# A change to a kernel

A Trainium2 kernel in raw Bass for eight cores. Each change is traced through the code before it is run; then its result is given, and at the end why.

## The inputs

The reference program's inputs, by name, type and shape, before any split over the cores:

~~~text
L0_attn_x: float32 [4, 4096, 1024]
L0_attn_A_ssm: float32 [1024, 16]
L0_attn_B_ssm: float32 [1024, 16]
L0_attn_C_ssm: float32 [1024, 16]
L0_attn_D_ssm: float32 [1024]
L0_attn_scale1: float32 [1024]
L0_attn_scale2: float32 [1024]
L0_attn_w1: float32 [1024, 4096]
L0_attn_b1: float32 [4096]
L0_attn_w2: float32 [4096, 1024]
L0_attn_b2: float32 [1024]
L0_ffn_g_shared: float32 [1024]
L0_ffn_W1_s: float32 [2, 1024, 4096]
L0_ffn_b1_s: float32 [2, 4096]
L0_ffn_W2_s: float32 [2, 4096, 1024]
L0_ffn_b2_s: float32 [2, 1024]
L0_ffn_g_routed: float32 [1024]
L0_ffn_W1_r: float32 [8, 1024, 4096]
L0_ffn_b1_r: float32 [8, 4096]
L0_ffn_W2_r: float32 [8, 4096, 1024]
L0_ffn_b2_r: float32 [8, 1024]
L0_ffn_centroids: float32 [1024, 8]
~~~

## The kernel

This version passes the check below. Parts that the changes do not touch are left out, as marked.

~~~python
import contextlib
import numpy as np
import ml_dtypes
import concourse.bass as bass
import concourse.mybir as mybir
from concourse.bass_utils import run_bass_kernel_spmd
F32 = mybir.dt.float32
BF16 = mybir.dt.bfloat16
AF = mybir.ActivationFunctionType
ALU = mybir.AluOpType
AX = mybir.AxisListType
D = 1024
G = 8
NS = 16
HID = 4096
NH = HID // 128
NER, NES = 8, 2
EPS_LN = 1e-5
EPS_RMS = 1e-6
EPS_FFN = 1.1920929e-7
TT = 512
NCORES = 8
U32 = mybir.dt.uint32
SLOTS = (4, 4, 4, 4, 4, 4, 3, 3, 2, 2, 2, 2, 1, 1, 1)
NI = len(SLOTS)
T0 = [sum(SLOTS[:i]) for i in range(NI + 1)]
NPT = T0[NI]
BT = 512
NSLOT = 8
NCH = 16
BATCH, SEQ = 4, 4096
CL = 16
CB = 64
NG4 = 32
def build_program(NT=4):
    TC = NT * TT
    NC = TC // CL
    NTG = TC // 128
    nc = bass.Bass("TRN2", target_bir_lowering=False)
    dr = {}
    def din(name, shape, dt=F32):
        dr[name] = nc.dram_tensor(name, list(shape), dt, kind="ExternalInput")
    din("x", (TC, D))
    din("xp", (TC, D))
    din("W1a", (NCH * 128, 2048))
    din("W2a", (NCH * 128, 2048))
    din("W1s", (NES * NCH * 128, 2048))
    din("W2s", (NES * NCH * 128, 2048))
    din("W1r", (NER * NCH * 128, 2048))
    din("W2r", (NER * NCH * 128, 2048))
    din("A_c", (128, 2048))
    din("B_c", (128, 2048))
    din("C_c", (128, 2048))
    din("A_t", (128, 128))
    din("B_t", (128, 128))
    din("C_t", (128, 128))
    din("s1_c", (128, 128))
    din("D_c", (128, 128))
    din("DTC", (128, 20))
    din("SHIFT", (128, CL * 128))
    din("SAMEQ", (128, 128))
    din("SAMEJ", (128, 128))
    din("SAMEJB", (128, 128), BF16)
    din("s2_r", (128, G))
    din("gs_r", (128, G))
    din("gr_r", (128, G))
    din("b1a_r", (128, NH))
    din("b1s_r", (128, NES * NH))
    din("b1r_t", (NER * 128, NH))
    din("b2r", (NER, D))
    din("b2a0", (128, D))
    din("b2s0", (128, D))
    din("b2s1", (128, D))
    din("cent_r", (128, G * NER))
    din("IDENT", (128, 128))
    din("ONESBF", (128, 128), BF16)
    din("IDENTB", (128, 128), BF16)
    din("TRI", (128, 128), BF16)
    din("IOTAS", (128, 96))
    out_h = nc.dram_tensor("out", [TC, D], F32, kind="ExternalOutput")
    z_d = nc.dram_tensor("z_d", [TC, D], F32, kind="Internal")
    xs_d = nc.dram_tensor("xs_d", [NPT * 128, D], BF16, kind="Internal")
    y_d = nc.dram_tensor("y_d", [NPT * 128, D], F32, kind="Internal")
    es = contextlib.ExitStack()
    with es:
        def sbt(name, shape, dt=F32):
            return es.enter_context(nc.sbuf_tensor(name, list(shape), dt))
        def sem(name):
            return es.enter_context(nc.semaphore(name))
        XB = sbt("XB", (128, 2 * G * TC))
        BIG = XB[:, 0:G * TC]
        XR = XB[:, G * TC:2 * G * TC]
        MXS = sbt("MXS", (128, 8192))
        SCR = sbt("SCR", (128, 9536))
        COEF = sbt("COEF", (128, 320))
        BIA = sbt("BIA", (128, (1 + NES) * NH))
        B1T = sbt("B1T", (128, 2 * NH))
        B2ROW = sbt("B2ROW", (128, D))
        CENT = sbt("CENT", (128, G * NER))
        IOT = sbt("IOT", (128, 96))
        IDE = sbt("IDE", (128, 128))
        IDB = sbt("IDB", (128, 128), BF16)
        TRI = sbt("TRIB", (128, 128), BF16)
        ONE = sbt("ONE", (128, 128), BF16)
        CONSTV = sbt("CONSTV", (128, 16))
        ps = [es.enter_context(nc.psum_tensor(f"ps{i}", [128, TT], F32))
              for i in range(8)]
        ld_ssm = sem("ld_ssm")
        ld_const = sem("ld_const")
        ld_x = [sem(f"ld_x{i}") for i in range(4)]
        st_z = [sem(f"st_z{i}") for i in range(4)]
        ld_zx = sem("ld_zx")
        ld_b2a = sem("ld_b2a")
        ld_ring = [sem(f"ld_ring{i}") for i in range(NSLOT)]
        ld_b2s = sem("ld_b2s")
        zero_xs = sem("zero_xs")
        put_xs = sem("put_xs")
        ld_xs = sem("ld_xs")
        ld_b1 = [sem("ld_b1_0"), sem("ld_b1_1")]
        ld_b2 = sem("ld_b2")
        st_y = [sem(f"st_y{i}") for i in range(4)]
        ld_y = [sem("ld_y0"), sem("ld_y1")]
        st_out = sem("st_out")
        dve_done = sem("dve_done")
        AT = {}
        act_set = sem("act_set")
        act_tc = sem("act_tc")
        act_sq = sem("act_sq")
        act_st = sem("act_st")
        act_norm = sem("act_norm")
        act_tw = sem("act_tw")
        act_z = sem("act_z")
        act_inv = sem("act_inv")
        act_mb = sem("act_mb")
        act_x = sem("act_x")
        act_st4 = sem("act_st4")
        act_acc = sem("act_acc")
        act_sig = sem("act_sig")
        act_u = sem("act_u")
        act_r = sem("act_r")
        pe_tc = sem("pe_tc")
        pe_sum = sem("pe_sum")
        pe_sq = sem("pe_sq")
        pe_v = sem("pe_v")
        pe_y = sem("pe_y")
        pe_zs = sem("pe_zs")
        pe_mt = sem("pe_mt")
        pe_xt = sem("pe_xt")
        pe_lg = sem("pe_lg")
        pe_cs = sem("pe_cs")
        pe_ut = sem("pe_ut")
        pe_rk = sem("pe_rk")
        pe_u1 = sem("pe_u1")
        pe_u2 = sem("pe_u2")
        pe_tr = sem("pe_tr")
        pe_r1 = sem("pe_r1")
        pe_r2 = sem("pe_r2")
        block = es.enter_context(nc.Block())
        CONSTS = (0.0, 1.0, -0.5, -1.0, EPS_LN, EPS_RMS, EPS_FFN)
        for i, val in enumerate(CONSTS):
            nc.const_aps.register(F32, float(val), CONSTV[:, i:i + 1])
        Vc = MXS[:, 0:2048]
        Tc = MXS[:, 2048:4096]
        Wc = MXS[:, 4096:6144]
        Ac = SCR[:, 0:2048]
        Bc = SCR[:, 2048:4096]
        Cc = SCR[:, 4096:6144]
        (S1C, DC, At, Bt, Ct, T1, T2) = [
            SCR[:, 6144 + 128 * i:6272 + 128 * i] for i in range(7)]
        SHIFT = MXS[:, 6144:8192]
        SAMEQ = SCR[:, 7288:7416]
        SAMEJ = SCR[:, 7416:7544]
        SAMEJB = SCR[:, 7544:7608].bitcast(BF16)
        DTN = SCR[:, 7608:7624]
        DTP = SCR[:, 7624:7625]
        J15 = SCR[:, 7625:7626]
        IS15 = SCR[:, 7626:7627]
        dA16 = SCR[:, 7640:7768]
        KV = SCR[:, 7768:7896]
        (MU, VAR_, VE_, RS_, QV_, NT2) = [
            SCR[:, 7896 + 256 * i:8152 + 256 * i] for i in range(6)]
        AAc = B2ROW[:, 0:256]
        ABc = B2ROW[:, 256:512]
        RR = B2ROW[:, 512:640]
        INV = B2ROW[:, 640:768]
        MS = B2ROW[:, 768:896]
        XBc = XB[:, :].rearrange("p (c g) -> p c g", g=128)
        XRc = XR.rearrange("p (c g) -> p c g", g=128)
        mbf = BIG[:, 0:8192].bitcast(BF16)
        ZER = SCR[:, 8192:9216]
        def sqx(i):
            o = 6144 + (i % 2) * 1024
            return MXS[:, o:o + 1024].bitcast(BF16).rearrange(
                "p (c g) -> p c g", g=32)
        def Te(g):
            o = (g % 16) * 128
            return SCR[:, o:o + 128]
        def We(g):
            o = 6144 + (g % 16) * 128
            return MXS[:, o:o + 128]
        def Ve(g):
            o = 4096 + (g % 8) * 128
            return SCR[:, o:o + 128]
        def Sb(g):
            o = 2048 + (g % 8) * 256
            return SCR[:, o:o + 256]
        def sqz(k):
            o = 5120 + (k % 2) * 256
            return SCR[:, o:o + 256].bitcast(BF16)
        def z4(k):
            return XRc[:, :, 4 * k:4 * k + 4]
        def chunks(h, q, c0, c1):
            o = h * G * TC + c0 * 128
            return XB[q * 16:(q + 1) * 16, o:o + (c1 - c0) * 128].rearrange(
                "p (c g) -> p c g", g=128)
        def rows(t, q, c0, c1):
            return t[c0 * CL:c1 * CL, q * 128:(q + 1) * 128].rearrange(
                "(c j) g -> j c g", j=CL)
        xn_bf = MXS[:, :].bitcast(BF16)
        xn_v = xn_bf.rearrange("p (dg t) -> p dg t", t=TC)
        def cv8(i):
            return COEF[:, 280 + i * G:280 + (i + 1) * G]
        MVB = 8192 + 1208
        R8 = [SCR[:, 8192 + 128 * i:8192 + 128 * (i + 1)] for i in range(7)]
        LG, SG, M1, M2, EX, TQ, CU = R8
        MB = SCR[:, 9088:9152].bitcast(BF16)
        MV = SCR[:, 9152:9184]
        ST6 = SCR[:, 9184:9208]
        C16 = [SCR[:, 9208 + 16 * i:9208 + 16 * (i + 1)] for i in range(16)]
        (VE, RS, NT_, QV, I4, AA, AB, S1, SB, G1, G2, DN, PF, P1F, P2F,
         SM) = C16
        P1U = P1F.bitcast(U32)
        P2U = P2F.bitcast(U32)
        CS8 = SCR[:, 9464:9472]
        NB8 = SCR[:, 9472:9480]
        CB8 = SCR[:, 9480:9488]
        BS8 = SCR[:, 9488:9496]
        EID = SCR[:, 9496:9511]
        IDX = COEF[:, 0:NI * NCH].bitcast(U32)
        BIX = COEF[:, 240:255].bitcast(U32)
        EIX = COEF[:, 255:270].bitcast(U32)
        IO8 = IOT[:, 0:8]
        CI = IOT[:, 23:39]
        SIZE = IOT[:, 40:55]
        BASE = IOT[:, 55:70]
        TIE = IOT[:, 70:78]
        K128 = IOT[:, 78:94]
        def g3(ap, e=8):
            return ap.rearrange("p (g e) -> p g e", e=e)
        def over_e(col, e=8):
            return col.unsqueeze(2).broadcast_to(
                [col.shape[0], col.shape[1], e])
        def over_g(row, g):
            return row.unsqueeze(1).broadcast_to(
                [row.shape[0], g, row.shape[1]])
        OH = XR[:, 14336:14456]
        SW = XR[:, 14456:14576]
        SC_ = XR[:, 14576:14696]
        RST = XR[:, 14696:14816]
        LO15 = XR[:, 14816:14831]
        PA = XR[:, 14848:15088]
        PB = XR[:, 15088:15328]
        PC = XR[:, 15328:15568]
        uh_all = XR[:, 0:8192].bitcast(BF16)
        uh_all = XR[:, 0:8192].bitcast(BF16)
        hR = XR[:, 0:8192].bitcast(BF16)
        hF = XR[:, 0:4096].bitcast(BF16)
        hS = XR[:, 8192:12288].bitcast(BF16)
        xs_sb = XR[:, 12288:14336].bitcast(BF16)
        B2T = XR[:, 12288:13312]
        XT = [XR[:, 8192:9216], XR[:, 9216:10240]]
        ZX = XR[:, 4096:12288]
        xgT = [XR[:, 14336:16384].bitcast(BF16),
               XR[:, 10240:12288].bitcast(BF16)]
        ygat = [[XR[:, (2 * a + b) * 1024:(2 * a + b + 1) * 1024]
                 for b in range(2)] for a in range(2)]
        MEAN = MV.rearrange("p (g c) -> p g c", c=2)[:, :, 0]
        VAR = MV.rearrange("p (g c) -> p g c", c=2)[:, :, 1]
        def uh(tg):
            return uh_all[:, tg * 1024:(tg + 1) * 1024]
        def acc(tg, dmh=None):
            if dmh is None:
                return BIG[:, tg * 1024:(tg + 1) * 1024]
            return BIG[:, tg * 1024 + dmh * 512:tg * 1024 + (dmh + 1) * 512]
        def ystage(s_):
            return XR[:, 8192 + s_ * 512:8192 + (s_ + 1) * 512]
        def ring(j):
            o = (j % NSLOT) * 1024
            return SCR[:, o:o + 1024].bitcast(BF16)
        def ps_bf(i):
            return ps[i][:, :].bitcast(BF16)
        NF = 8
        NU = NF + NES * 8
        NSSM = 13
        NCONST = 11
        DC_N = 40
        @block.vector
        def _(vector):
            n = [0]
            def done(ins, *key):
                ins.then_inc(dve_done, 1)
                n[0] += 1
                if key:
                    AT[key] = n[0]
            def own():
                vector.wait_ge(dve_done, n[0])
            def tt_(out, a, c, op, *key):
                own()
                done(vector.tensor_tensor(out, a, c, op), *key)
            def ts_(out, a, s1, s2, op0, op1, *key):
                own()
                done(vector.tensor_scalar(out, a, s1, s2, op0, op1), *key)
            def stt_(out, a, s, c, op0, op1, *key):
                own()
                done(vector.scalar_tensor_tensor(out, a, s, c, op0, op1),
                     *key)
# ... lines 317 to 347 left out
            for sb in range(4):
# ... lines 349 to 358 left out
                done(vector.reduce_sum(
                    va, ps[b0 + 1][:, :].rearrange("p (c g) -> p c g", g=8),
                    AX.X), "sums", sb)
                ts_(mu, mu, 1.0 / D, None, ALU.mult, ALU.bypass)
                tt_(nt, mu, mu, ALU.mult)
                stt_(va, va, 1.0 / D, nt, ALU.mult, ALU.subtract)
                ts_(ve, va, EPS_LN, None, ALU.add, ALU.bypass, "ve0", sb)
                own()
                done(vector.reciprocal(qv, ve))
# ... lines 368 to 384 left out
            def expand_v(k):
                if k >= 2:
                    vector.wait_ge(pe_v, k - 1)
                o = 4096 + (k % 2) * 512
                done(vector.tensor_tensor(
                    SCR[:, o:o + 512].rearrange("p (g q n) -> p g q n",
                                                q=G, n=NS),
                    gn3(Vc)[:, 4 * k:4 * k + 4, :].unsqueeze(2)
                    .broadcast_to([128, 4, G, NS]),
                    SAMEQ.rearrange("p (q n) -> p q n", n=NS).unsqueeze(1)
                    .broadcast_to([128, 4, G, NS]), ALU.mult), "ve", k)
            def add_y(k):
                vector.wait_ge(pe_y, k + 1)
                done(vector.tensor_tensor(
                    z4(k), z4(k), over_e(RR, 4), ALU.mult))
                own()
                done(vector.tensor_tensor(
                    z4(k), z4(k),
                    ps[4 + k % 3][:, :].rearrange("p (g c) -> p c g", g=4),
                    ALU.add), "z", k)
# ... lines 405 to 428 left out
            for blk in range(17):
                if blk < 16:
                    for c in range(8 * blk, 8 * blk + 2):
                        done(vector.tensor_scalar(
                            mbf[:, c * 128:(c + 1) * 128], XRc[:, c, :],
                            INV[:, c:c + 1], None, ALU.mult, ALU.bypass),
                            "mb", blk)
                if blk > 0:
# ... lines 437 to 491 left out
            done(vector.tensor_copy(CS8, ps[6][:, 0:8]), "cs")
            ts_(VE, VAR, EPS_LN, None, ALU.add, ALU.bypass, "ve")
            own()
            done(vector.reciprocal(QV, VE))
# ... lines 496 to 502 left out
            stt_(AB, MEAN, -1.0, AA, ALU.mult, ALU.mult)
            ts_(S1, RS, 1.0, None, ALU.add, ALU.bypass)
            stt_(SB, MEAN, -1.0, RS, ALU.mult, ALU.mult, "coef4")
            own()
# ... lines 507 to 539 left out
            vector.wait_ge(act_sig, 1)
            ts_(SG, SG, 1.0, None, ALU.add, ALU.bypass)
            own()
            done(vector.reciprocal(SG, SG))
# ... lines 544 to 577 left out
            for i, size in enumerate(SLOTS):
# ... lines 579 to 586 left out
                done(vector.max(TQ[:, 8:16], TQ[:, 0:8]))
                ts_(oh, TQ[:, 0:8], TQ[:, 8:9], None, ALU.is_equal,
                    ALU.bypass)
                stt_(NB8, oh, -float(size), NB8, ALU.mult, ALU.add)
# ... lines 591 to 607 left out
            done(vector.reduce_sum(EID, g3(SW), AX.X))
            stt_(IDX.rearrange("p (b c) -> p b c", c=NCH), over_e(EID, NCH),
                 float(NCH * 128), over_g(CI, NI), ALU.mult, ALU.add)
            ts_(BIX, EID, 128.0, CI[:, 0:1], ALU.mult, ALU.add)
            own()
# ... lines 613 to 637 left out
            def xg_evac(i):
                for tt in range(SLOTS[i]):
                    vector.wait_ge(pe_tr, T0[i] + tt + 1)
                    bank = (4 if i == 0 else 4 - 4 * ((i - 1) % 2)) + tt
                    done(vector.tensor_tensor(
                        xgT[i % 2].rearrange("p (dg t) -> p dg t", t=BT)
                        [:, :, tt * 128:(tt + 1) * 128],
                        ps_bf(bank).rearrange("p (dg t) -> p dg t", t=128),
                        over_e(cv8(4), 128), ALU.mult), "xg", i, tt)
# ... lines 647 to 670 left out
        def _(scalar):
# ... lines 672 to 696 left out
            for sb in range(4):
                c0 = sb * CB
                scalar.wait_ge(ld_x[sb], 128)
                for s_ in range(4):
                    i = 4 * sb + s_
# ... lines 702 to 724 left out
            def expand_tw(b):
# ... lines 726 to 732 left out
                o = (8 * b % 16) * 128
                for src, dst in ((Tc, SCR[:, o:o + 1024]),
                                 (Wc, MXS[:, 6144 + o:7168 + o])):
                    for q in range(G):
                        scalar.activation(
                            dst.rearrange(
                                "p (g q i) -> p g q i", q=G, i=CL)
                            [:, :, q, :],
                            src.rearrange("p (i g) -> p g i", g=128)
                            [:, 8 * b:8 * b + 8, :],
                            AF.Copy, scale=SAMEQ[:, q * CL:q * CL + 1]
                            ).then_inc(act_tw, 1)
            def square_z(k):
                scalar.wait_ge(dve_done, AT[("z", k)])
                if k >= 2:
                    scalar.wait_ge(pe_zs, k - 1)
                scalar.activation(
                    sqz(k).rearrange("p (c g) -> p c g", g=4), z4(k),
                    AF.Square).then_inc(act_z, 1)
# ... lines 752 to 837 left out
        def _(tensor):
# ... lines 839 to 846 left out
            for sb in range(4):
                c0 = sb * CB
                b0 = 2 * (sb % 2)
                tensor.wait_ge(ld_x[sb], 128)
                if sb >= 2:
                    tensor.wait_ge(dve_done, AT[("sums", sb - 2)])
# ... lines 853 to 867 left out
            def to_states(k):
                tensor.wait_ge(dve_done, AT[("ve", k)])
                if k >= 2:
                    tensor.wait_ge(dve_done, AT[("scan", k - 2)])
                for gi in range(4):
                    g = 4 * k + gi
                    ins = tensor.matmul(
                        ps[2 * (k % 2) + gi // 2][:, (gi % 2) * 256:
                                                  (gi % 2 + 1) * 256],
                        Ve(g), XBc[:, :, g], start=True, stop=True)
                ins.then_inc(pe_v, 1)
            def sum_squares(k):
                tensor.wait_ge(act_z, k + 1)
                tensor.matmul(ps[7][:, :], SAMEJB, sqz(k), start=(k == 0),
                              stop=(k == NG4 - 1)).then_inc(pe_zs, 1)
# ... lines 883 to 914 left out
                        ps_bf(4 + blk % 4)[:, c * 128:(c + 1) * 128],
                        mbf[:, (8 * blk + c) * 128:(8 * blk + c + 1) * 128],
                        IDB[:, :])
                ins.then_inc(pe_mt, 1)
            def unit(u):
                hid = hF if u < NF else hS
                for kind in range(2):
                    j = u * 4 + kind
                    tensor.wait_ge(ld_ring[j % NSLOT], 16 * (j // NSLOT + 1))
                    w1c = ring(j)
                    for hs in range(2):
                        for tq in range(NT):
                            l = (kind * 2 + hs) * NT + tq
                            k = u * 16 + l
                            if k >= 4:
                                tensor.wait_ge(act_u, k - 3)
                            if kind == 0 and hs == 0 and u == 0:
                                tensor.wait_ge(dve_done,
                                               AT[("mT", tq * 4 + 3)])
                            if kind == 0 and hs == 0 and u == NF:
                                tensor.wait_ge(dve_done,
                                               AT[("xnT", tq * 4 + 3)])
                            last = None
                            for dg in range(G):
                                last = tensor.matmul(
                                    ps[l % 4][:, :],
                                    w1c[:, dg * 256 + hs * 128:
                                        dg * 256 + (hs + 1) * 128],
                                    xn_bf[:, dg * TC + tq * TT:
                                          dg * TC + (tq + 1) * TT],
                                    start=(dg == 0), stop=(dg == G - 1))
                            last.then_inc(pe_u1, 1)
                if u == NF:
                    tensor.wait_ge(dve_done, AT[("mb",)])
                    tensor.matmul(ps[4][:, 0:128], TRI[:, :], MB,
                                  start=True, stop=True)
                    tensor.matmul(ps[5][:, 0:128], ONE[:, :], MB,
                                  start=True, stop=True).then_inc(pe_rk, 1)
                    tensor.wait_ge(dve_done, AT[("rank",)])
                for dmh in range(2):
                    j = u * 4 + 2 + dmh
                    tensor.wait_ge(ld_ring[j % NSLOT], 16 * (j // NSLOT + 1))
                    w2c = ring(j)
                    for tg in range(NTG):
                        k = u * 32 + dmh * 16 + tg
                        if dmh == 0 and tg % 4 == 0:
                            tensor.wait_ge(act_u, u * 16 + 12 + tg // 4 + 1)
                        if k >= 4:
                            tensor.wait_ge(dve_done, AT[("u2", k - 4)])
                        last = None
                        for hsub in range(4):
                            last = tensor.matmul(
                                ps[4 + k % 4][:, :],
                                hid[:, hsub * TC + tg * 128:
                                    hsub * TC + (tg + 1) * 128],
                                w2c[:, hsub * 512:(hsub + 1) * 512],
                                start=(hsub == 0), stop=(hsub == 3))
                        last.then_inc(pe_u2, 1)
            for u in range(NF):
                unit(u)
            tensor.wait_ge(dve_done, AT[("ones32",)])
            tensor.wait_ge(act_u, NF * 16)
            last = None
            for dg in range(G):
                last = tensor.matmul(ps[6][:, 0:8], EX,
                                     CENT[:, dg * 8:(dg + 1) * 8],
                                     start=(dg == 0), stop=(dg == G - 1))
            last.then_inc(pe_cs, 1)
            def logits(tg):
                tensor.wait_ge(act_x, 2 * tg + 2)
                if tg >= 2:
                    tensor.wait_ge(dve_done, AT[("lgraw", tg - 2)])
                last = None
                for dg in range(G):
                    last = tensor.matmul(
                        ps[4 + tg % 2][:, 0:8],
                        XT[tg % 2][:, dg * 128:(dg + 1) * 128],
                        CENT[:, dg * 8:(dg + 1) * 8],
                        start=(dg == 0), stop=(dg == G - 1))
                last.then_inc(pe_lg, 1)
            for tg in range(NTG):
                b0 = (tg % 2) * 2
                if tg >= 2:
                    tensor.wait_ge(act_x, 2 * (tg - 1))
                for dg in range(G):
                    ins = tensor.transpose(
                        ps[b0 + dg // 4][:, (dg % 4) * 128:
                                         (dg % 4 + 1) * 128],
                        acc(tg)[:, dg * 128:(dg + 1) * 128], IDE[:, :])
                ins.then_inc(pe_xt, 1)
                if tg > 0:
                    logits(tg - 1)
            logits(NTG - 1)
            for tg in range(NTG):
                tensor.wait_ge(dve_done, AT[("uh", tg)])
                if tg >= 2:
                    tensor.wait_ge(dve_done, AT[("xnT", tg - 2)])
                else:
                    tensor.wait_ge(dve_done, AT[("cs",)])
                for dg in range(G):
                    ins = tensor.transpose(
                        ps_bf(6 + tg % 2)[:, dg * 128:(dg + 1) * 128],
                        uh(tg)[:, dg * 128:(dg + 1) * 128], IDB[:, :])
                ins.then_inc(pe_ut, 1)
            for u in range(NF, NU):
                unit(u)
            def transposes(i, bank):
                tensor.wait_ge(ld_xs, 16 * (i + 1))
                for tt in range(SLOTS[i]):
                    for dg in range(G):
                        ins = tensor.transpose(
                            ps_bf(bank + tt)[:, dg * 128:(dg + 1) * 128],
                            xs_sb[:, tt * 1024 + dg * 128:
                                  tt * 1024 + (dg + 1) * 128], IDB[:, :])
                    ins.then_inc(pe_tr, 1)
            tensor.wait_ge(dve_done, AT[("u2", NU * 32 - 1)])
            tensor.wait_ge(act_u, NU * 16)
            transposes(0, 4)
            for i in range(NI):
                base = 4 * (i % 2)
                other = 4 - base
                j0 = NU * 4 + i * 32
                tensor.wait_ge(dve_done, AT[("xg", i, SLOTS[i] - 1)])
                if i > 0:
                    tensor.wait_ge(dve_done, AT[("y", i - 1, 0)])
                for hc in range(NCH):
                    j = j0 + hc
                    tensor.wait_ge(ld_ring[j % NSLOT], 16 * (j // NSLOT + 1))
                    w1c = ring(j)
                    for hs in range(2):
                        hsub = hc * 2 + hs
                        if hsub >= 4:
                            tensor.wait_ge(act_r, i * NH + hsub - 3)
                        last = None
                        for dg in range(G):
                            last = tensor.matmul(
                                ps[base + hsub % 4][:, 0:128 * SLOTS[i]],
                                w1c[:, dg * 256 + hs * 128:
                                    dg * 256 + (hs + 1) * 128],
                                xgT[i % 2][:, dg * BT:
                                           dg * BT + 128 * SLOTS[i]],
                                start=(dg == 0), stop=(dg == G - 1))
                        last.then_inc(pe_r1, 1)
                    if hc == 11 and i + 1 < NI:
                        if i > 0:
                            tensor.wait_ge(dve_done, AT[("y", i - 1, 1)])
                        transposes(i + 1, other)
                if i + 1 < NI:
                    tensor.wait_ge(dve_done, AT[("xg", i + 1, SLOTS[i + 1] - 1)])
                elif i > 0:
                    tensor.wait_ge(dve_done, AT[("y", i - 1, 1)])
                for dmh in range(2):
                    bank = other if dmh == 0 else base
                    if dmh == 1:
                        tensor.wait_ge(act_r, (i + 1) * NH)
                    for h4 in range(8):
                        j = j0 + NCH + dmh * 8 + h4
                        tensor.wait_ge(ld_ring[j % NSLOT],
                                       16 * (j // NSLOT + 1))
                        w2c = ring(j)
                        last = None
                        for hq in range(4):
                            hsub = h4 * 4 + hq
                            if dmh == 0:
                                tensor.wait_ge(act_r, i * NH + hsub + 1)
                            for tt in range(SLOTS[i]):
                                last = tensor.matmul(
                                    ps[bank + tt][:, :],
                                    hR[:, hsub * BT + tt * 128:
                                       hsub * BT + (tt + 1) * 128],
                                    w2c[:, hq * 512:(hq + 1) * 512],
                                    start=(hsub == 0), stop=(hsub == NH - 1))
                        last.then_inc(pe_r2, 1)
        @block.gpsimd
        def _(gpsimd):
            gpsimd.wait_ge(pe_zs, NG4)
            def freed(j):
                if j < NU * 4:
                    u, kind = j // 4, j % 4
                    if kind < 2:
                        gpsimd.wait_ge(pe_u1, u * 16 + (kind + 1) * 8)
                    else:
                        gpsimd.wait_ge(pe_u2, u * 32 + (kind - 1) * 16)
                else:
                    i, kind = (j - NU * 4) // 32, (j - NU * 4) % 32
                    if kind < NCH:
                        gpsimd.wait_ge(pe_r1, i * NH + (kind + 1) * 2)
                    else:
                        gpsimd.wait_ge(pe_r2, i * 16 + kind - NCH + 1)
            def put_rows():
                gpsimd.wait_ge(dve_done, AT[("idx",)])
                gpsimd.wait_ge(zero_xs, 16 * NPT)
                for tg in range(NTG):
                    for pu in (P1U, P2U):
                        gpsimd.indirect_dma_start(
                            out=xs_d[:, :],
                            out_offset=bass.IndirectOffsetOnAxis(
                                ap=pu[:, tg:tg + 1], axis=0),
                            in_=uh(tg), in_offset=None
                            ).then_inc(put_xs, 16)
            for u in range(NU):
                e, c = u // 8, u % 8
                for kind in range(4):
                    j = u * 4 + kind
                    if j >= NSLOT:
                        freed(j - NSLOT)
                    ch = c * 2 + kind if kind < 2 else (kind - 2) * 8 + c
                    if u < NF:
                        src = dr["W1a" if kind < 2 else "W2a"]
                    else:
                        src = dr["W1s" if kind < 2 else "W2s"]
                        ch += (e - 1) * NCH
                    gpsimd.dma_start(out=ring(j),
                                     in_=src[ch * 128:(ch + 1) * 128, :]
                                     ).then_inc(ld_ring[j % NSLOT], 16)
                if u == NF + 2:
                    put_rows()
            for i in range(NI):
                j0 = NU * 4 + i * 32
                if i >= 2:
                    gpsimd.wait_ge(act_r, (i - 1) * NH)
                gpsimd.indirect_dma_start(
                    out=B1T[:, (i % 2) * NH:(i % 2 + 1) * NH],
                    out_offset=None, in_=dr["b1r_t"][:, :],
                    in_offset=bass.IndirectOffsetOnAxis(
                        ap=BIX[:, i:i + 1], axis=0)
                    ).then_inc(ld_b1[i % 2], 16)
                for hc in range(NCH):
                    j = j0 + hc
                    freed(j - NSLOT)
                    gpsimd.indirect_dma_start(
                        out=ring(j), out_offset=None, in_=dr["W1r"][:, :],
                        in_offset=bass.IndirectOffsetOnAxis(
                            ap=IDX[:, i * NCH + hc:i * NCH + hc + 1], axis=0)
                        ).then_inc(ld_ring[j % NSLOT], 16)
                if i == 0:
                    gpsimd.wait_ge(dve_done, AT[("acc0", NTG - 1)])
                else:
                    gpsimd.wait_ge(dve_done, AT[("y", i - 1, 1)])
                gpsimd.indirect_dma_start(
                    out=B2ROW[:, :], out_offset=None, in_=dr["b2r"][:, :],
                    in_offset=bass.IndirectOffsetOnAxis(
                        ap=EIX[:, i:i + 1], axis=0)
                    ).then_inc(ld_b2, 16)
                for kk in range(NCH):
                    j = j0 + NCH + kk
                    freed(j - NSLOT)
                    gpsimd.indirect_dma_start(
                        out=ring(j), out_offset=None, in_=dr["W2r"][:, :],
                        in_offset=bass.IndirectOffsetOnAxis(
                            ap=IDX[:, i * NCH + kk:i * NCH + kk + 1], axis=0)
                        ).then_inc(ld_ring[j % NSLOT], 16)
            for s_ in range(4):
                gpsimd.wait_ge(st_y[s_], 16 * ((2 * NPT + 3 - s_) // 4))
            for tg in range(NTG):
                if tg >= 2:
                    gpsimd.wait_ge(dve_done, AT[("out", tg - 2)])
                for kk, pu in enumerate((P1U, P2U)):
                    gpsimd.indirect_dma_start(
                        out=ygat[tg % 2][kk], out_offset=None,
                        in_=y_d[:, :],
                        in_offset=bass.IndirectOffsetOnAxis(
                            ap=pu[:, tg:tg + 1], axis=0)
                        ).then_inc(ld_y[tg % 2], 16)
        @block.sync
        def _(sync):
            def put_y(i):
                for dmh in range(2):
                    for tt in range(SLOTS[i]):
                        k = 2 * T0[i] + dmh * SLOTS[i] + tt
                        r0 = (T0[i] + tt) * 128
                        sync.wait_ge(dve_done, AT[("y", i, dmh)]
                                     - SLOTS[i] + 1 + tt)
                        sync.dma_start(
                            out=y_d[r0:r0 + 128, dmh * 512:(dmh + 1) * 512],
                            in_=ystage(k % 4)).then_inc(st_y[k % 4], 16)
            for dst, src in [
                    (Ac, dr["A_c"][:, :]),
                    (Bc, dr["B_c"][:, :]),
                    (Cc, dr["C_c"][:, :]),
                    (At, dr["A_t"][:, :]),
                    (Bt, dr["B_t"][:, :]),
                    (Ct, dr["C_t"][:, :]),
                    (S1C, dr["s1_c"][:, :]),
                    (DC, dr["D_c"][:, :]),
                    (SCR[:, 7608:7628], dr["DTC"][:, :]),
                    (SHIFT, dr["SHIFT"][:, :]),
                    (SAMEQ, dr["SAMEQ"][:, :]),
                    (SAMEJ, dr["SAMEJ"][:, :]),
                    (SAMEJB, dr["SAMEJB"][:, :])]:
                sync.dma_start(out=dst, in_=src).then_inc(ld_ssm, 16)
            for sb in range(4):
                src = dr["xp" if sb < 2 else "x"]
                lo = (sb % 2) * CB
                for q in range(G):
                    sync.dma_start(
                        out=chunks(sb // 2, q, lo, lo + CB),
                        in_=rows(src, q, lo, lo + CB)).then_inc(ld_x[sb], 16)
            for dst, src in [
                    (IDE[:, :], dr["IDENT"][:, :]),
                    (IDB[:, :], dr["IDENTB"][:, :]),
                    (TRI[:, :], dr["TRI"][:, :]),
                    (IOT[:, :], dr["IOTAS"][:, :]),
                    (CENT[:, :], dr["cent_r"][:, :]),
                    (ONE[:, :], dr["ONESBF"][:, :]),
                    (cv8(1), dr["s2_r"][:, :]),
                    (cv8(3), dr["gs_r"][:, :]),
                    (cv8(4), dr["gr_r"][:, :]),
                    (BIA[:, 0:NH], dr["b1a_r"][:, :]),
                    (BIA[:, NH:(1 + NES) * NH], dr["b1s_r"][:, :])]:
                sync.dma_start(out=dst, in_=src).then_inc(ld_const, 16)
            sync.wait_ge(dve_done, AT[("z", NG4 - 1)])
            for b in range(4):
                for q in range(G):
                    sync.dma_start(
                        out=rows(z_d, q, 32 * b, 32 * b + 32),
                        in_=chunks(1, q, 32 * b, 32 * b + 32)
                        ).then_inc(st_z[b], 16)
            sync.wait_ge(dve_done, AT[("mT", 15)])
            sync.dma_start(out=B2ROW[:, :], in_=dr["b2a0"][:, :]
                           ).then_inc(ld_b2a, 16)
            for b in range(4):
                sync.wait_ge(st_z[b], 128)
            for b in range(4):
                if b > 0:
                    sync.wait_ge(dve_done, AT[("zx", b + 1)])
                for t, src in ((0, z_d), (1, dr["x"])):
                    sync.dma_start(
                        out=ZX[:, t * 4096:(t + 1) * 4096].rearrange(
                            "p (t d) -> p t d", d=D),
                        in_=src[b * 512:(b + 1) * 512, :].rearrange(
                            "(t p) d -> p t d", p=128)
                        ).then_inc(ld_zx, 16)
                if b == 0:
                    sync.wait_ge(dve_done, AT[("zeros",)])
                    for i in range(NPT):
                        sync.dma_start(
                            out=xs_d[i * 128:(i + 1) * 128, :],
                            in_=ZER[:, 0:512].bitcast(BF16)
                            ).then_inc(zero_xs, 16)
            sync.wait_ge(dve_done, AT[("u2", 31)])
            sync.wait_ge(dve_done, AT[("zx", 5)])
            sync.dma_start(out=B2ROW[:, :], in_=dr["b2s0"][:, :]
                           ).then_inc(ld_b2s, 16)
            sync.dma_start(out=B2T, in_=dr["b2s1"][:, :]
                           ).then_inc(ld_b2s, 16)
            sync.wait_ge(put_xs, 2 * NTG * 16)
            for i in range(NI):
                if i > 0:
                    sync.wait_ge(pe_tr, T0[i])
                else:
                    sync.wait_ge(dve_done, AT[("b2sum",)])
                sync.dma_start(
                    out=xs_sb[:, 0:SLOTS[i] * D].rearrange(
                        "p (t d) -> p t d", d=D),
                    in_=xs_d[T0[i] * 128:T0[i + 1] * 128, :].rearrange(
                        "(t p) d -> p t d", p=128)).then_inc(ld_xs, 16)
                if i > 0:
                    put_y(i - 1)
            put_y(NI - 1)
            sync.wait_ge(st_out, 16 * NTG)
        return nc
def _prep_shared(inp):
    f32 = np.float32
    r = {}
    rs = lambda a: np.ascontiguousarray(a)
    A = np.asarray(inp["L0_attn_A_ssm"], f32)
    B = np.asarray(inp["L0_attn_B_ssm"], f32)
    C = np.asarray(inp["L0_attn_C_ssm"], f32)
    rep = lambda M: rs(np.repeat(M.reshape(G, 128 * NS), CL, axis=0))
    tra = lambda M: rs(M.reshape(G, 128, NS).transpose(0, 2, 1)
                       .reshape(128, 128))
    vecc = lambda v: rs(np.repeat(np.asarray(v, f32).reshape(G, 128), CL,
                                  axis=0))
    r["A_c"], r["B_c"], r["C_c"] = rep(A), rep(B), rep(C)
    r["A_t"], r["B_t"], r["C_t"] = tra(A), tra(B), tra(C)
    r["s1_c"] = vecc(inp["L0_attn_scale1"])
    r["D_c"] = vecc(inp["L0_attn_D_ssm"])
    vec8 = lambda v: rs(np.asarray(v, f32).reshape(G, 128).T)
    r["s2_r"] = vec8(inp["L0_attn_scale2"])
    r["gs_r"] = vec8(inp["L0_ffn_g_shared"])
    r["gr_r"] = vec8(inp["L0_ffn_g_routed"])
    r["b1a_r"] = rs(np.asarray(inp["L0_attn_b1"], f32).reshape(NH, 128).T)
    r["b1s_r"] = rs(np.asarray(inp["L0_ffn_b1_s"], f32)
                    .reshape(NES, NH, 128).transpose(2, 0, 1)
                    .reshape(128, NES * NH))
    r["b1r_t"] = rs(np.asarray(inp["L0_ffn_b1_r"], f32)
                    .reshape(NER, NH, 128).transpose(0, 2, 1)
                    .reshape(NER * 128, NH))
    r["b2r"] = np.asarray(inp["L0_ffn_b2_r"], f32)
    b2s = np.asarray(inp["L0_ffn_b2_s"], f32)
    r["b2s0"] = rs(np.broadcast_to(b2s[0:1], (128, D)))
    r["b2s1"] = rs(np.broadcast_to(b2s[1:2], (128, D)))
    r["b2a0"] = rs(np.broadcast_to(np.asarray(inp["L0_attn_b2"], f32)[None, :],
                                   (128, D)))
    r["cent_r"] = rs(np.asarray(inp["L0_ffn_centroids"], f32)
                     .reshape(G, 128, NER).transpose(1, 0, 2)
                     .reshape(128, G * NER))
    lay1 = lambda a: rs(np.asarray(a, f32).reshape(-1, G, 128, NCH, 256)
                        .transpose(0, 3, 2, 1, 4).reshape(-1, 2048))
    lay2 = lambda a: rs(np.asarray(a, f32).reshape(-1, 8, 4, 128, 2, 512)
                        .transpose(0, 4, 1, 3, 2, 5).reshape(-1, 2048))
    r["W1a"] = lay1(inp["L0_attn_w1"])
    r["W2a"] = lay2(inp["L0_attn_w2"])
    r["W1s"] = lay1(inp["L0_ffn_W1_s"])
    r["W2s"] = lay2(inp["L0_ffn_W2_s"])
    r["W1r"] = lay1(inp["L0_ffn_W1_r"])
    r["W2r"] = lay2(inp["L0_ffn_W2_r"])
    r["IDENTB"] = np.eye(128, dtype=f32).astype(ml_dtypes.bfloat16)
    r["TRI"] = np.triu(np.ones((128, 128), f32), 1).astype(ml_dtypes.bfloat16)
    io = np.zeros((128, 96), f32)
    io[:, 0:8] = np.arange(8)
    io[:, 23:39] = np.arange(16)[None, :] * 128 + np.arange(128)[:, None]
    io[:, 40:55] = 128 * np.array(SLOTS)
    io[:, 55:70] = 128 * np.array(T0[:NI])
    io[:, 70:78] = -np.arange(8) / 1024.0
    io[:, 78:94] = 128 * np.arange(16)
    r["IOTAS"] = io
    r["IDENT"] = np.eye(128, dtype=f32)
    r["ONESBF"] = np.ones((128, 128), dtype=ml_dtypes.bfloat16)
    import math as _m
    dt = np.exp(np.linspace(_m.log(0.001), _m.log(0.1), NS)).astype(f32)
    j = np.arange(128) % CL
    q = np.arange(128) // CL
# ... lines 1339 to 1344 left out
    i = np.arange(CL)
    r["SHIFT"] = rs(((q[:, None, None] == q[None, None, :])
                     & (j[:, None, None] == j[None, None, :] + CL - 1
                        - i[None, :, None]))
                    .astype(f32).reshape(128, CL * 128))
    r["SAMEQ"] = (q[:, None] == q[None, :]).astype(f32)
    r["SAMEJ"] = (j[:, None] == j[None, :]).astype(f32)
    r["SAMEJB"] = r["SAMEJ"].astype(ml_dtypes.bfloat16)
    return r
def kernel(**inputs):
    TC = 2048
    NT = TC // TT
# ... lines 1357 to 1368 left out
    outs = [res.results[c]["out"] for c in range(NCORES)]
    return np.concatenate(outs, axis=0).reshape(BATCH, SEQ, D)
~~~

## The check

Each version is built for the chip and then run in the instruction-level simulator with its race detector on. The run must end, and the outputs must be finite and agree with the reference within bounds. A version can fail by a data race, a semaphore race, a deadlock, NaN or inf, wrong values, a read of memory that it has not written, or a refusal by the build. The simulator fills memory that was never written with NaN and refuses most reads of bytes that still belong to an earlier tile. The race detector takes semaphore waits and drains, with what follows from them, as order. Queue order serves between TensorE's matmuls and transposes, except in the row-tile case below; on another engine it does not order a compute instruction's write after an earlier compute instruction's read, whatever the distance. It also counts as data races, when nothing orders them, two engines on one PSUM bank and 32-partition quadrant, reads included; two matmuls from different row tiles of one tiling mode into one bank and quadrant; and two Pool instructions in which different Q7 cores both read or both write the same 16 partitions, the cores being counted from each operand's start partition. A wait on an engine's compute instruction covers its earlier compute instructions. Most reads of SBUF or PSUM bytes last written under another tensor's name are refused, padding included.

## Change 1, to the kernel above

~~~diff
--- before.py
+++ after.py
@@ -80,6 +80,10 @@
     out_h = nc.dram_tensor("out", [TC, D], F32, kind="ExternalOutput")
     z_d = nc.dram_tensor("z_d", [TC, D], F32, kind="Internal")
     xs_d = nc.dram_tensor("xs_d", [NPT * 128, D], BF16, kind="Internal")
+    W1b = nc.dram_tensor("W1b", [NER * NCH * 128, 2048], BF16,
+                         kind="Internal")
+    W2b = nc.dram_tensor("W2b", [NER * NCH * 128, 2048], BF16,
+                         kind="Internal")
     y_d = nc.dram_tensor("y_d", [NPT * 128, D], F32, kind="Internal")
     es = contextlib.ExitStack()
     with es:
@@ -114,6 +118,7 @@
         ld_ring = [sem(f"ld_ring{i}") for i in range(NSLOT)]
         ld_b2s = sem("ld_b2s")
         zero_xs = sem("zero_xs")
+        copy_w = sem("copy_w")
         put_xs = sem("put_xs")
         ld_xs = sem("ld_xs")
         ld_b1 = [sem("ld_b1_0"), sem("ld_b1_1")]
@@ -1087,6 +1092,22 @@
                         last.then_inc(pe_r2, 1)
         @block.gpsimd
         def _(gpsimd):
+            ncopy = [0]
+            def copies(n):
+                for _ in range(n):
+                    k = ncopy[0]
+                    if k == 256:
+                        return
+                    if k >= 6:
+                        gpsimd.wait_ge(copy_w, 16 * (k - 5))
+                    r0 = k // 2 * 128
+                    dst, src = ((W1b, "W1r"), (W2b, "W2r"))[k % 2]
+                    gpsimd.dma_start(
+                        out=dst[r0:r0 + 128, :],
+                        in_=dr[src][r0:r0 + 128, :]).then_inc(copy_w, 16)
+                    ncopy[0] += 1
+            gpsimd.wait_ge(ld_x[3], 128)
+            copies(80)
             gpsimd.wait_ge(pe_zs, NG4)
             def freed(j):
                 if j < NU * 4:
@@ -1127,8 +1148,10 @@
                     gpsimd.dma_start(out=ring(j),
                                      in_=src[ch * 128:(ch + 1) * 128, :]
                                      ).then_inc(ld_ring[j % NSLOT], 16)
+                    copies(2)
                 if u == NF + 2:
                     put_rows()
+            gpsimd.wait_ge(copy_w, 16 * 256)
             for i in range(NI):
                 j0 = NU * 4 + i * 32
                 if i >= 2:
@@ -1143,7 +1166,7 @@
                     j = j0 + hc
                     freed(j - NSLOT)
                     gpsimd.indirect_dma_start(
-                        out=ring(j), out_offset=None, in_=dr["W1r"][:, :],
+                        out=ring(j), out_offset=None, in_=W1b[:, :],
                         in_offset=bass.IndirectOffsetOnAxis(
                             ap=IDX[:, i * NCH + hc:i * NCH + hc + 1], axis=0)
                         ).then_inc(ld_ring[j % NSLOT], 16)
@@ -1160,7 +1183,7 @@
                     j = j0 + NCH + kk
                     freed(j - NSLOT)
                     gpsimd.indirect_dma_start(
-                        out=ring(j), out_offset=None, in_=dr["W2r"][:, :],
+                        out=ring(j), out_offset=None, in_=W2b[:, :],
                         in_offset=bass.IndirectOffsetOnAxis(
                             ap=IDX[:, i * NCH + kk:i * NCH + kk + 1], axis=0)
                         ).then_inc(ld_ring[j % NSLOT], 16)
~~~

### Trace

1. The hunks in order.
   - Two Internal DRAM tensors are added, `W1b` and `W2b`, each [16384, 2048] BF16.
   - One semaphore, `copy_w`, is added.
   - The gpsimd block gets `copies(n)`, then a wait on `ld_x[3]` and `copies(80)` ahead of the `pe_zs` wait.
   - `copies(2)` follows every ring load of the `NU` loop.
   - `gpsimd.wait_ge(copy_w, 16 * 256)` precedes the routed loop.
   - The `W1r` gathers read `W1b`, and the `W2r` gathers read `W2b`.

2. Shapes and legality. `NER * NCH * 128` = 8·16·128 = 16384 rows, matching `W1r` and `W2r`. A copy goes from F32 DRAM to BF16 DRAM, which is a cast. The Trainium skill's page "DMA: Bandwidth & Descriptors" says that a cast during DMA is for the GpSimd software path only, and these copies are issued on `gpsimd`. A copy covers 128 rows of 2048 contiguous elements. The gathers now go from BF16 to the BF16 `ring(j)`, with the same 2048-element row and the same index range. SBUF does not grow. The operands are legal.

3. Is every row copied?
   - k=0 writes `W1b` rows 0:128 and k=1 writes `W2b` rows 0:128.
   - k=128 has r0 = 8192 and writes `W1b` 8192:8320.
   - k=255 has r0 = 127·128 = 16256 and writes `W2b` 16256:16384.

   The calls offer 80 + 96·2 = 272 trips, because `NU` = 8 + 16 = 24 units of 4 loads. The return at `k == 256` stops exactly after the last row. Destinations are disjoint, so copies in flight together do not write the same bytes.

4. Are reads of the new tensors ordered after their writes? The first gather comes after `gpsimd.wait_ge(copy_w, 16 * 256)`. The copies contribute 256·16 = 4096 in all, so that value needs every increment of every copy. Gathers follow it on the same issuing engine. Unwritten data and a DRAM race on `W1b`/`W2b` are closed by this line.

5. Can the early copies deadlock? `gpsimd.wait_ge(ld_x[3], 128)` needs the eight loads that sync issues for sb=3. In sync's printed list the thirteen `ld_ssm` loads and all x loads precede its first wait. `copies(80)` waits only on `copy_w`, raised by copies already issued, so the following `pe_zs` wait is reached. Inside the `NU` loop each `copies(2)` likewise waits only for earlier copies, which depend on nobody's buffer. Ring loads are delayed but never made cyclic. `put_rows` keeps its waits on `("idx",)` and `zero_xs`.

6. Which increments can meet the throttle wait? The lines are `if k >= 6: gpsimd.wait_ge(copy_w, 16 * (k - 5))` and `.then_inc(copy_w, 16)`.
   - At k=6 the wait is for 16. Copies 0 to 5 have been issued with no wait among them, and together they can add up to 96. The intention is that copy 0 has completed.
   - At k=7 the wait is for 32, with copies 0 to 6 issued, able to give 112.
   - At k=79 the wait is for 1184, with 79·16 = 1264 possible.
   - At k=255 the wait is for 4000, with 4080 possible.

   So at every throttle there are 80 more units outstanding than the wait needs.

7. Does the shared queue fix which copy supplies the count? The same DMA page says that each of the 16 SDMA engines posts its own +1 after its own data, and that the engines finish independently. It says that when two DMAs in flight share one semaphore, a wait for the earlier one can pass on the later one's early increments. Issue order on gpsimd therefore does not single out copy 0. At k=6 the value 16 can be assembled from engines' shares of copies 0 to 5. No other wait separates those copies; the `ld_x[3]` wait precedes all of them.

8. Is this harmless because no data is read behind the throttle? The copies touch disjoint rows, and step 4's final wait is exact, so the values come out right whichever increments satisfy the throttle. A wait that different increments can meet is nevertheless a semaphore race in itself, and the check fails on one whatever the data. A correct result does not close this.

9. How do the kernel's other printed semaphores compare?
   - `ld_x[sb]` takes eight loads, and its wait is for all 128.
   - `zero_xs` takes 41 stores, and its wait is for 16·41.
   - `put_xs` takes 32 scatters, and its wait is for 512.
   - `ld_ring[j % NSLOT]` has its next load issued only after `freed(j - NSLOT)`, which follows matmuls that waited for the previous one.
   - `ld_xs` issues load i only after `pe_tr` reaches `T0[i]`, which follows the earlier load's wait.
   - `ld_b1`, `ld_y` and `st_y` are split by parity or slot.

   In each printed case the wait is for the full outstanding total, or one transfer per semaphore is in flight. Only `copy_w` breaks this, with six in flight and a wait on a partial total.

10. Remaining places. `freed` still gates `ring(j)`, and `copies` touches no SBUF tile. `ld_ring` counts are unchanged, since copies signal `copy_w` only. `W1r` and `W2r` are inputs that nobody writes. The lines of `unit` in view wait on `ld_ring`, not on copies. No second fault appears.

11. Weighing. Coverage, legality, ordering of the gathers and progress all close. What stays open is `wait_ge(copy_w, 16 * (k - 5))`, first met at k=6 near the start of the run and on every schedule issued with six copies outstanding. The forecast is a semaphore race on `copy_w`. The residual doubt is whether the detector treats the increments of copies from one gpsimd queue as ordered; if it did, the version would pass with correct values.

Verdict before the run: it fails with a semaphore race (chance of passing: 27 in 100).

### Result

The version failed with a semaphore race.

~~~text
SemaphoreRace: Pool (I-23833) waits for semaphore $122 copy_w >= 16, which can be met by Pool (I-23827) (incremented it to 16) and also by Pool (I-23832) (incremented it to 96): on hardware the wait may pass after either.
~~~

## Trying a fix

Steps 6 to 8 already found this fault. The wait for 16 is k = 6's throttle; I-23827 is copy 0 and I-23832 is copy 5, whose increment to 96 is the sixth of six. Each copy in flight needs its own semaphore, with the window of six kept.

~~~diff
--- before.py
+++ after.py
@@ -119,5 +119,5 @@
         ld_b2s = sem("ld_b2s")
         zero_xs = sem("zero_xs")
-        copy_w = sem("copy_w")
+        copy_w = [sem(f"copy_w{i}") for i in range(6)]
         put_xs = sem("put_xs")
         ld_xs = sem("ld_xs")
@@ -1100,10 +1100,11 @@
                         return
                     if k >= 6:
-                        gpsimd.wait_ge(copy_w, 16 * (k - 5))
+                        gpsimd.wait_ge(copy_w[k % 6], 16 * (k // 6))
                     r0 = k // 2 * 128
                     dst, src = ((W1b, "W1r"), (W2b, "W2r"))[k % 2]
                     gpsimd.dma_start(
                         out=dst[r0:r0 + 128, :],
-                        in_=dr[src][r0:r0 + 128, :]).then_inc(copy_w, 16)
+                        in_=dr[src][r0:r0 + 128, :]
+                        ).then_inc(copy_w[k % 6], 16)
                     ncopy[0] += 1
             gpsimd.wait_ge(ld_x[3], 128)
@@ -1152,5 +1153,6 @@
                 if u == NF + 2:
                     put_rows()
-            gpsimd.wait_ge(copy_w, 16 * 256)
+            for s_ in range(6):
+                gpsimd.wait_ge(copy_w[s_], 16 * ((256 + 5 - s_) // 6))
             for i in range(NI):
                 j0 = NU * 4 + i * 32
~~~

Before copy k, slot k % 6 has received exactly k // 6 copies, so the throttle waits for its full total and only one copy per semaphore is in flight. The final waits ask for 43 copies on slots 0 to 3 and 42 on slots 4 and 5, together 256, so the gathers stay covered. Five more semaphores are needed. The remaining risk is a later fault that the early stop hid. Chance of passing: 91 in 100.

The patched version passed the check.

The run confirms that six semaphores with full-total waits clear the report and that no second fault was hidden behind it; the patched version was not run on a chip. The patch cures the fault: the window of six, the casts and the early copies all stay, and nothing is given up. The final waits, six in place of one, were only run together with the throttle. No other printed semaphore needs mending.

## Why change 1 failed

The deciding rule is in the DMA page of the Trainium skill: the engines of a DMA finish independently, so when DMAs in flight share one semaphore, a wait for less than their total can pass on a later one's early increments. One issuing queue does not help, because nothing orders completions across engines. Before the change no such wait existed: the gathers read the inputs `W1r` and `W2r`, which nobody writes, and needed no copy.

On a chip the early pass would loosen the limit of six in flight. The copies write disjoint rows, and the gathers stand behind `gpsimd.wait_ge(copy_w, 16 * 256)`, which needs every increment, so data would not be harmed (not run).

The trace in hindsight. The forecast was right. Steps 6 to 8 decided it, and they hold. Recounted: 80 + 96·2 = 272 trips, 4096 in all, 1184 against 1264 at k=79, 4000 against 4080 at k=255, the 41 stores of `zero_xs`. The result settles the doubt in step 11: the detector does not take increments of copies from one gpsimd queue as ordered. The patched version keeps the casts, `copies(80)` and the DRAM tensors, which supports steps 2, 3 and 5; it replaces the final wait of step 4 with six, so for the single wait step 4 rests on its count. Step 10 rested on `unit` as printed. The waits on `ld_b1` and `ld_y`, and those that separate the stores of one `st_y` slot, stand in left-out lines, so for these step 9 is borne out only by the passing run. Nothing left out decided the case.

To carry over. When a change throttles several DMAs in flight, check each increment that a wait does not count: it is safe only when it is ordered after the wait or after the increments that the wait counts. Issue from one queue gives DMAs in flight together neither order, so a partial total on a semaphore they share names no particular copy.
